# Second-layer attention: earlier evacuation of the first eight heads and an output projection moved inside the head loop, gathered in one PSUM bank

A Trainium2 kernel in raw Bass, reviewed for correctness before it was run.

## The reference

~~~python
import numpy as np
import jax
import jax.numpy as jnp
def _softmax(x, axis=-1):
    return jax.nn.softmax(x, axis=axis)
def _gelu(x):
    return jax.nn.gelu(x, approximate=True)
def _silu(x):
    return jax.nn.silu(x)
def _sigmoid(x):
    return jax.nn.sigmoid(x)
def _layernorm(x, axis=-1, eps=1e-05):
    m = jnp.mean(x, axis=axis, keepdims=True)
    v = jnp.var(x, axis=axis, keepdims=True)
    return (x - m) / jnp.sqrt(v + eps)
def _scatter_add(tgt, idx, src, axis=0):
    return tgt.at[idx].add(src)
def _segment_sum(src, seg, n):
    return jax.ops.segment_sum(src, seg, n)
kernel_name = 'mk_recurrent_d2_jaxref_r8_cbe195'
def setup_inputs(seed: int=0):
    np.random.seed(seed)
    _w = jnp.asarray
    def _L0_attn_setup():
        import jax, jax.numpy as jnp
        import numpy as np
        H, P, N, G, K, CS = (64, 64, 128, 8, 4, 32)
        EMB = 256
        INTER = H * P
        CONV_DIM = INTER + 2 * G * N
        PROJ = INTER + CONV_DIM + H
        EPS = 1e-06
        def _segsum(x):
            L = x.shape[-1]
            lo = jnp.tril(jnp.ones((L, L), bool), -1)
            cum = jnp.cumsum(jnp.where(lo, x[..., None], 0.0), axis=-2)
            return jnp.where(jnp.tril(jnp.ones((L, L), bool)), cum, -jnp.inf)
        def _ssd(input_states, in_proj_w, conv_w, conv_b, dt_bias, A_log, D, norm_w, out_proj_w):
            b, s, _ = input_states.shape
            proj = input_states @ in_proj_w.T
            gate = proj[..., :INTER]
            h_BC = proj[..., INTER:INTER + CONV_DIM]
            dt = proj[..., INTER + CONV_DIM:]
            xc = jnp.transpose(h_BC, (0, 2, 1))
            yc = jax.lax.conv_general_dilated(xc, conv_w, (1,), [(K - 1, 0)], feature_group_count=CONV_DIM, dimension_numbers=('NCH', 'OIH', 'NCH'))
            h_BC = jax.nn.silu(jnp.transpose(yc + conv_b[None, :, None], (0, 2, 1)))
            hidden = h_BC[..., :INTER]
            Bx = h_BC[..., INTER:INTER + G * N]
            Cx = h_BC[..., INTER + G * N:]
            A = -jnp.exp(A_log)
            dt2 = jax.nn.softplus(dt + dt_bias)
            hid = hidden.reshape(b, s, H, P)
            pad = (CS - s % CS) % CS
            total = s + pad
            n_c = total // CS
            def padseq(t):
                return jnp.pad(t, [(0, 0), (0, pad)] + [(0, 0)] * (t.ndim - 2))
            D_res = padseq(hid) * D[None, None, :, None]
            hid_c = padseq(hid * dt2[..., None]).reshape(b, n_c, CS, H, P)
            rep = H // G
            B_c = padseq(jnp.tile(Bx.reshape(b, s, G, N), (1, 1, rep, 1))).reshape(b, n_c, CS, H, N)
            C_c = padseq(jnp.tile(Cx.reshape(b, s, G, N), (1, 1, rep, 1))).reshape(b, n_c, CS, H, N)
            A_c = jnp.transpose(padseq(A * dt2).reshape(b, n_c, CS, H), (0, 3, 1, 2))
            A_cum = jnp.cumsum(A_c, axis=-1)
            L = jnp.exp(_segsum(A_c))
            Gm = jnp.einsum('bcihn,bcjhn->bcijh', C_c, B_c)
            M = Gm * jnp.transpose(L, (0, 2, 3, 4, 1))
            Yd = jnp.einsum('bcijh,bcjhp->bcihp', M, hid_c)
            decay = jnp.exp(A_cum[..., -1:] - A_cum)
            B_dec = B_c * jnp.transpose(decay, (0, 2, 3, 1))[..., None]
            state = jnp.einsum('bclhn,bclhp->bchpn', B_dec, hid_c)
            Sd_out = jnp.exp(A_cum)
            Yoff = jnp.einsum('bclhn,bchpn->bclhp', C_c, state) * jnp.transpose(Sd_out, (0, 2, 3, 1))[..., None]
            y = (Yd + Yoff + D_res.reshape(b, n_c, CS, H, P)).reshape(b, total, H, P)[:, :s]
            y = y.reshape(b, s, INTER)
            yg = y * jax.nn.silu(gate)
            var = jnp.mean(yg * yg, axis=-1, keepdims=True)
            normed = norm_w * (yg * jax.lax.rsqrt(var + EPS))
            return normed @ out_proj_w.T
        key = jax.random.key(seed)
        ks = jax.random.split(key, 4)
        return {'input_states': jax.random.normal(ks[0], (1, 512, EMB), jnp.float32), 'in_proj_w': jax.random.normal(ks[1], (PROJ, EMB), jnp.float32) * 0.02, 'conv_w': jax.random.normal(ks[2], (CONV_DIM, 1, K), jnp.float32) * 0.1, 'conv_b': jnp.zeros((CONV_DIM,), jnp.float32), 'dt_bias': jnp.ones((H,), jnp.float32), 'A_log': jnp.log(jnp.arange(1, H + 1, dtype=jnp.float32)), 'D': jnp.ones((H,), jnp.float32), 'norm_w': jnp.ones((INTER,), jnp.float32), 'out_proj_w': jax.random.normal(ks[3], (EMB, INTER), jnp.float32) * 0.02}
    _L0_attn_in = _L0_attn_setup()
    def _L0_ffn_setup():
        import jax, jax.numpy as jnp
        import numpy as np
        TOPK = 2
        key = jax.random.key(seed)
        ks = jax.random.split(key, 6)
        B, T, H, S, r, ad = (2, 512, 256, 32, 16, 32)
        h = jax.random.normal(ks[0], (B, T, H), dtype=jnp.float32)
        Wr = jax.random.normal(ks[1], (S, H), dtype=jnp.float32) * 0.02
        U = jax.random.normal(ks[2], (S, H, r), dtype=jnp.float32) * 0.02
        V = jax.random.normal(ks[3], (S, r, H), dtype=jnp.float32) * 0.02
        attr = jax.random.normal(ks[4], (S, ad), dtype=jnp.float32) * 0.02
        Wa = jax.random.normal(ks[5], (1, ad), dtype=jnp.float32) * 0.02
        return {'h': h, 'Wr': Wr, 'U': U, 'V': V, 'attr': attr, 'Wa': Wa}
    _L0_ffn_in = _L0_ffn_setup()
    def _L1_attn_setup():
        import jax, jax.numpy as jnp
        import numpy as np
        D_MODEL = 256
        NUM_HEADS = 16
        HEAD_DIM = D_MODEL // NUM_HEADS
        B, T = (4, 256)
        key = jax.random.key(seed)
        ks = jax.random.split(key, 9)
        s = 1.0 / np.sqrt(D_MODEL)
        inp = {'x': jax.random.normal(ks[0], (B, T, D_MODEL), dtype=jnp.float32)}
        for i, name in enumerate(['q', 'k', 'v', 'o']):
            inp[f'W{name}'] = jax.random.uniform(ks[1 + 2 * i], (D_MODEL, D_MODEL), minval=-s, maxval=s, dtype=jnp.float32)
            inp[f'b{name}'] = jax.random.uniform(ks[2 + 2 * i], (D_MODEL,), minval=-s, maxval=s, dtype=jnp.float32)
        return inp
    _L1_attn_in = _L1_attn_setup()
    def _L1_ffn_setup():
        import jax, jax.numpy as jnp
        import numpy as np
        def _sparsify_2to4(h):
            B, S, I = h.shape
            g = h.reshape(B, S, I // 4, 4)
            a = jnp.abs(g)
            _, idx = jax.lax.top_k(a, 2)
            pos = jnp.arange(4)
            mask = (pos == idx[..., 0:1]) | (pos == idx[..., 1:2])
            return (g * mask.astype(g.dtype)).reshape(B, S, I)
        key = jax.random.key(seed)
        k1, k2, k3, k4 = jax.random.split(key, 4)
        B, S, H, I = (4, 256, 256, 1024)
        x = jax.random.normal(k1, (B, S, H), dtype=jnp.float32)
        w_gate = jax.random.normal(k2, (H, I), dtype=jnp.float32) / np.sqrt(H)
        w_up = jax.random.normal(k3, (H, I), dtype=jnp.float32) / np.sqrt(H)
        w_down = jax.random.normal(k4, (I, H), dtype=jnp.float32) / np.sqrt(I)
        return {'x': x, 'w_gate': w_gate, 'w_up': w_up, 'w_down': w_down}
    _L1_ffn_in = _L1_ffn_setup()
    _d = {'L0_attn_input_states': _L0_attn_in['input_states'], 'L0_attn_in_proj_w': _L0_attn_in['in_proj_w'], 'L0_attn_conv_w': _L0_attn_in['conv_w'], 'L0_attn_conv_b': _L0_attn_in['conv_b'], 'L0_attn_dt_bias': _L0_attn_in['dt_bias'], 'L0_attn_A_log': _L0_attn_in['A_log'], 'L0_attn_D': _L0_attn_in['D'], 'L0_attn_norm_w': _L0_attn_in['norm_w'], 'L0_attn_out_proj_w': _L0_attn_in['out_proj_w'], 'L0_ffn_Wr': _L0_ffn_in['Wr'], 'L0_ffn_U': _L0_ffn_in['U'], 'L0_ffn_V': _L0_ffn_in['V'], 'L0_ffn_attr': _L0_ffn_in['attr'], 'L0_ffn_Wa': _L0_ffn_in['Wa'], 'L1_attn_Wq': _L1_attn_in['Wq'], 'L1_attn_bq': _L1_attn_in['bq'], 'L1_attn_Wk': _L1_attn_in['Wk'], 'L1_attn_bk': _L1_attn_in['bk'], 'L1_attn_Wv': _L1_attn_in['Wv'], 'L1_attn_bv': _L1_attn_in['bv'], 'L1_attn_Wo': _L1_attn_in['Wo'], 'L1_attn_bo': _L1_attn_in['bo'], 'L1_ffn_w_gate': _L1_ffn_in['w_gate'], 'L1_ffn_w_up': _L1_ffn_in['w_up'], 'L1_ffn_w_down': _L1_ffn_in['w_down']}
    _x0 = _d['L0_attn_input_states']
    _d['L0_attn_input_states'] = jax.random.normal(jax.random.fold_in(jax.random.key(seed), 1), (4, 256, 256), dtype=_x0.dtype)
    del _x0
    return _d
def reference(L0_attn_input_states, L0_attn_in_proj_w, L0_attn_conv_w, L0_attn_conv_b, L0_attn_dt_bias, L0_attn_A_log, L0_attn_D, L0_attn_norm_w, L0_attn_out_proj_w, L0_ffn_Wr, L0_ffn_U, L0_ffn_V, L0_ffn_attr, L0_ffn_Wa, L1_attn_Wq, L1_attn_bq, L1_attn_Wk, L1_attn_bk, L1_attn_Wv, L1_attn_bv, L1_attn_Wo, L1_attn_bo, L1_ffn_w_gate, L1_ffn_w_up, L1_ffn_w_down):
    def _L0_attn_ref(input_states, in_proj_w, conv_w, conv_b, dt_bias, A_log, D, norm_w, out_proj_w):
        import jax, jax.numpy as jnp
        import numpy as np
        H, P, N, G, K, CS = (64, 64, 128, 8, 4, 32)
        EMB = 256
        INTER = H * P
        CONV_DIM = INTER + 2 * G * N
        PROJ = INTER + CONV_DIM + H
        EPS = 1e-06
        def _segsum(x):
            L = x.shape[-1]
            lo = jnp.tril(jnp.ones((L, L), bool), -1)
            cum = jnp.cumsum(jnp.where(lo, x[..., None], 0.0), axis=-2)
            return jnp.where(jnp.tril(jnp.ones((L, L), bool)), cum, -jnp.inf)
        def _ssd(input_states, in_proj_w, conv_w, conv_b, dt_bias, A_log, D, norm_w, out_proj_w):
            b, s, _ = input_states.shape
            proj = input_states @ in_proj_w.T
            gate = proj[..., :INTER]
            h_BC = proj[..., INTER:INTER + CONV_DIM]
            dt = proj[..., INTER + CONV_DIM:]
            xc = jnp.transpose(h_BC, (0, 2, 1))
            yc = jax.lax.conv_general_dilated(xc, conv_w, (1,), [(K - 1, 0)], feature_group_count=CONV_DIM, dimension_numbers=('NCH', 'OIH', 'NCH'))
            h_BC = jax.nn.silu(jnp.transpose(yc + conv_b[None, :, None], (0, 2, 1)))
            hidden = h_BC[..., :INTER]
            Bx = h_BC[..., INTER:INTER + G * N]
            Cx = h_BC[..., INTER + G * N:]
            A = -jnp.exp(A_log)
            dt2 = jax.nn.softplus(dt + dt_bias)
            hid = hidden.reshape(b, s, H, P)
            pad = (CS - s % CS) % CS
            total = s + pad
            n_c = total // CS
            def padseq(t):
                return jnp.pad(t, [(0, 0), (0, pad)] + [(0, 0)] * (t.ndim - 2))
            D_res = padseq(hid) * D[None, None, :, None]
            hid_c = padseq(hid * dt2[..., None]).reshape(b, n_c, CS, H, P)
            rep = H // G
            B_c = padseq(jnp.tile(Bx.reshape(b, s, G, N), (1, 1, rep, 1))).reshape(b, n_c, CS, H, N)
            C_c = padseq(jnp.tile(Cx.reshape(b, s, G, N), (1, 1, rep, 1))).reshape(b, n_c, CS, H, N)
            A_c = jnp.transpose(padseq(A * dt2).reshape(b, n_c, CS, H), (0, 3, 1, 2))
            A_cum = jnp.cumsum(A_c, axis=-1)
            L = jnp.exp(_segsum(A_c))
            Gm = jnp.einsum('bcihn,bcjhn->bcijh', C_c, B_c)
            M = Gm * jnp.transpose(L, (0, 2, 3, 4, 1))
            Yd = jnp.einsum('bcijh,bcjhp->bcihp', M, hid_c)
            decay = jnp.exp(A_cum[..., -1:] - A_cum)
            B_dec = B_c * jnp.transpose(decay, (0, 2, 3, 1))[..., None]
            state = jnp.einsum('bclhn,bclhp->bchpn', B_dec, hid_c)
            Sd_out = jnp.exp(A_cum)
            Yoff = jnp.einsum('bclhn,bchpn->bclhp', C_c, state) * jnp.transpose(Sd_out, (0, 2, 3, 1))[..., None]
            y = (Yd + Yoff + D_res.reshape(b, n_c, CS, H, P)).reshape(b, total, H, P)[:, :s]
            y = y.reshape(b, s, INTER)
            yg = y * jax.nn.silu(gate)
            var = jnp.mean(yg * yg, axis=-1, keepdims=True)
            normed = norm_w * (yg * jax.lax.rsqrt(var + EPS))
            return normed @ out_proj_w.T
        return _ssd(input_states, in_proj_w, conv_w, conv_b, dt_bias, A_log, D, norm_w, out_proj_w)
    def _L0_ffn_ref(h, Wr, U, V, attr, Wa):
        import jax, jax.numpy as jnp
        import numpy as np
        TOPK = 2
        S = Wr.shape[0]
        sc = jnp.einsum('bth,sh->bts', h, Wr)
        _, idx = jax.lax.top_k(sc, TOPK)
        m = jax.nn.one_hot(idx, S, dtype=sc.dtype).sum(axis=-2)
        g = jax.nn.softmax(sc, axis=-1) * m
        g = g / (g.sum(axis=-1, keepdims=True) + 1e-08)
        hU = jnp.einsum('bth,shr->btsr', h, U)
        out = jnp.einsum('bts,btsr,srh->bth', g, hU, V)
        aw = jax.nn.sigmoid(attr @ Wa[0])
        gate = (g @ aw)[..., None]
        return out * (0.9 + 0.2 * gate)
    def _L1_attn_ref(x, Wq, bq, Wk, bk, Wv, bv, Wo, bo):
        import jax, jax.numpy as jnp
        import numpy as np
        D_MODEL = 256
        NUM_HEADS = 16
        HEAD_DIM = D_MODEL // NUM_HEADS
        B, T = (4, 256)
        Bx, Tx, _ = x.shape
        H, Dh = (NUM_HEADS, HEAD_DIM)
        q = (x @ Wq.T + bq).reshape(Bx, Tx, H, Dh).transpose(0, 2, 1, 3)
        k = (x @ Wk.T + bk).reshape(Bx, Tx, H, Dh).transpose(0, 2, 1, 3)
        v = (x @ Wv.T + bv).reshape(Bx, Tx, H, Dh).transpose(0, 2, 1, 3)
        scale = 1.0 / np.sqrt(Dh).astype(np.float32)
        scores = jnp.einsum('bhqd,bhkd->bhqk', q, k) * scale
        attn = jax.nn.softmax(scores, axis=-1)
        out = jnp.einsum('bhqk,bhkd->bhqd', attn, v)
        out = out.transpose(0, 2, 1, 3).reshape(Bx, Tx, H * Dh)
        return out @ Wo.T + bo
    def _L1_ffn_ref(x, w_gate, w_up, w_down):
        import jax, jax.numpy as jnp
        import numpy as np
        def _sparsify_2to4(h):
            B, S, I = h.shape
            g = h.reshape(B, S, I // 4, 4)
            a = jnp.abs(g)
            _, idx = jax.lax.top_k(a, 2)
            pos = jnp.arange(4)
            mask = (pos == idx[..., 0:1]) | (pos == idx[..., 1:2])
            return (g * mask.astype(g.dtype)).reshape(B, S, I)
        h = jax.nn.silu(jnp.einsum('bsh,hi->bsi', x, w_gate)) * jnp.einsum('bsh,hi->bsi', x, w_up)
        h_sparse = _sparsify_2to4(h)
        return jnp.einsum('bsi,ih->bsh', h_sparse, w_down)
    x = L0_attn_input_states
    xn = _layernorm(x, axis=-1)
    s = _L0_attn_ref(xn, L0_attn_in_proj_w, L0_attn_conv_w, L0_attn_conv_b, L0_attn_dt_bias, L0_attn_A_log, L0_attn_D, L0_attn_norm_w, L0_attn_out_proj_w)
    g = _silu(_L0_ffn_ref(xn, L0_ffn_Wr, L0_ffn_U, L0_ffn_V, L0_ffn_attr, L0_ffn_Wa))
    x = x + s * g
    xn = _layernorm(x, axis=-1)
    s = _L1_attn_ref(xn, L1_attn_Wq, L1_attn_bq, L1_attn_Wk, L1_attn_bk, L1_attn_Wv, L1_attn_bv, L1_attn_Wo, L1_attn_bo)
    g = _silu(_L1_ffn_ref(xn, L1_ffn_w_gate, L1_ffn_w_up, L1_ffn_w_down))
    x = x + s * g
    return x
_drawn_inputs = setup_inputs
def setup_inputs(seed=0):
    import zlib
    import numpy as np
    out = dict(_drawn_inputs(seed))
    spreads = {'L0_attn_conv_b': (0.0, 0.68),
     'L0_attn_dt_bias': (1.0, 0.6),
     'L0_attn_D': (1.0, 0.6),
     'L0_attn_norm_w': (1.0, 0.6)}
    factors = {'L0_attn_in_proj_w': 4.705,
     'L0_attn_conv_w': 8.0,
     'L0_attn_A_log': 8.0,
     'L0_attn_out_proj_w': 4.657,
     'L0_ffn_Wr': 4.837,
     'L0_ffn_U': 4.661,
     'L0_ffn_V': 4.671,
     'L0_ffn_attr': 22.513,
     'L0_ffn_Wa': 8.0,
     'L1_attn_Wq': 8.0,
     'L1_attn_bq': 8.0,
     'L1_attn_Wk': 8.0,
     'L1_attn_bk': 64.0,
     'L1_attn_Wv': 7.737,
     'L1_attn_bv': 8.0,
     'L1_attn_Wo': 5.661,
     'L1_attn_bo': 21.792,
     'L1_ffn_w_gate': 4.058,
     'L1_ffn_w_up': 3.796,
     'L1_ffn_w_down': 3.793}
    for name, (base, spread) in spreads.items():
        noise = np.random.default_rng([zlib.crc32(name.encode()), seed]).standard_normal(out[name].shape)
        drawn = base * np.exp(spread * noise) if base else spread * noise
        out[name] = jnp.asarray(drawn.astype(out[name].dtype))
    for name, factor in factors.items():
        out[name] = (out[name] * factor).astype(out[name].dtype)
    return out
~~~

## The kernel before

This version passed the check below.

Parts that the change does not touch are left out, as marked.

~~~python
from contextlib import ExitStack
import concourse.bass as bass
from concourse import mybir
F32 = mybir.dt.float32
BF16 = mybir.dt.bfloat16
F16 = mybir.dt.float16
U32 = mybir.dt.uint32
ALU = mybir.AluOpType
ACT = mybir.ActivationFunctionType
AX = mybir.AxisListType
P = 128
TOK, BATCH, SEQ, EMB = 1024, 4, 256, 256
TT = TOK // P
KE = EMB // P
HALF = TOK // 2
HT = HALF // P
HEADS, HD, STATE, GROUPS, TAPS, CS = 64, 64, 128, 8, 4, 32
INTER = HEADS * HD
CT = INTER // P
CONV = INTER + 2 * GROUPS * STATE
CONV_T = CONV // P
PROJ = INTER + CONV + HEADS
EXPERTS, RANK = 32, 16
AH, AD = 16, 16
FF = 1024
FT = FF // P
LN_EPS, RMS_EPS = 1e-5, 1e-6
X_SCALE, W_SCALE = 2048.0, 64.0
UNSCALE = 1.0 / (X_SCALE * W_SCALE)
P_SCALE = 32768.0
def build(nc, t_in, out):
    ctx = ExitStack()
    with ctx:
        def sb(name, shape, dt=F32):
            return ctx.enter_context(nc.sbuf_tensor(name, shape, dt))
        def sem(name):
            return ctx.enter_context(nc.semaphore(name))
        bank = [ctx.enter_context(nc.psum_tensor(f"bank{i}", [P, 512], F32)) for i in range(8)]
# ... lines 39 to 90 left out
        AREA = 16640
# ... lines 92 to 265 left out
        NJ = CT // 4
        block = ctx.enter_context(nc.Block())
        @block.sync
        def _(sp_):
# ... lines 270 to 285 left out
            for g in range(GROUPS):
# ... lines 287 to 291 left out
                if g == 3:
# ... lines 293 to 296 left out
                    sp_.dma_start(wv, t_in["wv"].rearrange("(k p) e -> p k e", p=P)).then_inc(attn_in, 16)
                    sp_.dma_start(wo[:, :, :], t_in["wo"]).then_inc(attn_in, 16)
                    sp_.dma_start(bq[:, :], t_in["bq"]).then_inc(attn_in, 16)
                    sp_.dma_start(bk[:, :], t_in["bk"]).then_inc(attn_in, 16)
                    sp_.dma_start(bv[:, :], t_in["bv"].partition_broadcast(P)).then_inc(attn_in, 16)
                    sp_.dma_start(bo[:, :], t_in["bo"].partition_broadcast(P)).then_inc(attn_in, 16)
            for half in range(2):
                with sp_.Fori(0, NJ) as j:
                    for s in range(4):
                        sp_.wait_ge(wl_ready, 4 * j + (s + half * CT + GROUPS - 3))
                        sp_.dma_start(wring[:, s, 0, :, :], win_dram[:, :, bass.ds(j * (4 * P) + (INTER + s * P), P)]).then_inc(w_in[s], 16)
                        sp_.dma_start(wring[:, s, 1, :, :], win_dram[:, :, bass.ds(j * (4 * P) + s * P, P)]).then_inc(w_in[s], 16)
            sp_.wait_ge(out_done, 2 * CT)
            sp_.dma_start(big[:, 0:2048].rearrange("p (k c) -> p k c", k=KE),
# ... lines 311 to 315 left out
            for h in range(2):
                sp_.wait_ge(y_ready, 2 * h + 2)
                sp_.dma_start(out_dram[:, h * HT:(h + 1) * HT, :], s1[:, h * HT:(h + 1) * HT, :]).then_inc(y_out, 16)
            sp_.wait_ge(y_out, 32)
        @block.gpsimd
        def _(pool):
# ... lines 322 to 336 left out
            pool.tensor_tensor(dd[:, :, :], diag[:, None, :].broadcast_to([P, HEADS, CS]),
                               d_row[:, :, None].broadcast_to([P, HEADS, CS]), ALU.mult).then_inc(pool_const, 1)
            pool.wait_ge(bcp_done, 4)
            hi_part(2, 0, 32)
# ... lines 341 to 356 left out
            def m_first(half, p, n):
                pool.wait_ge(exp_done, n + 1)
                e = decay[:, half * HT:(half + 1) * HT, bass.ds(4 * p, 4)]
                pool.tensor_tensor(e2, e2, e[:, :, :, None].broadcast_to([P, HT, 4, CS]), ALU.mult).then_inc(e2d_ready, 1)
            def m_last(half, p, n):
                pool.wait_ge(m_g, n + 1)
                e = dts[:, half * HT:(half + 1) * HT, bass.ds(4 * p, 4)]
                pool.tensor_tensor(ms, ms, e[:, :, :, None].broadcast_to([P, HT, 4, CS]), ALU.mult).then_inc(m_dt, 1)
                pool.wait_ge(m_dt, n + 1)
                if not isinstance(n, int) or n > 0:
                    pool.wait_ge(mb_ready, n)
                d = dd[:, bass.ds(4 * p, 4), :]
                pool.tensor_tensor(mc, ms, d[:, None, :, :].broadcast_to([P, HT, 4, CS]), ALU.add).then_inc(m_ready, 1)
            def add_square(half, n, s):
                pool.wait_ge(sq_ready, n + 1)
                pool.wait_ge(ssq_done, n + 1)
                pool.tensor_tensor(ssq[:, half, :], ssq[:, half, :], sq[s % 2], ALU.add).then_inc(ssq_done, 1)
            mask_a(0, 0).then_inc(r1_ready, 1)
            pool.wait_ge(decay_ready, 1)
            pool.wait_ge(attn_in, 16 * 8)
            pool.tensor_tensor(wqk16[:, 0, :, :, :].rearrange("p w k c -> p (w k c)"), wqk.rearrange("p w k c -> p (w k c)"),
                               w_scale[:, :].broadcast_to([P, 2 * KE * 4 * P]), ALU.mult).then_inc(attn_hi, 1)
            pool.tensor_tensor(wv16[:, 0, :, :], wv, w_scale[:, :, None].broadcast_to([P, KE, EMB]), ALU.mult).then_inc(attn_hi, 1)
            m_first(0, 0, 0)
            pool.wait_ge(seg_done, 1)
# ... lines 382 to 426 left out
            with pool.Fori(0, 2) as hf:
                for gt in range(2):
                    b = u = 2 * hf + gt
                    for h in range(AH):
                        if h >= 2:
                            pool.wait_ge(pT_done, b * AH + h - 1)
                        pool.wait_ge(rden_ready, b * AH + h + 1)
                        pool.tensor_tensor(pn[h % 2], pr[h % 2], rden[:, :, h, None].broadcast_to([P, 2, SEQ]), ALU.mult)\
                            .then_inc(pn_ready, 1)
# ... lines 436 to 440 left out
                        if h == 9:
                            pool.tensor_tensor(win[2], beats[1], beats[2], ALU.add).then_inc(ff_step, 1)
                        if h == 10:
                            pool.wait_ge(cmp_done, 6 * u + 5)
                            pool.tensor_tensor(win[3], beats[3], beats[4], ALU.add).then_inc(ff_step, 1)
                        if h == 11:
                            pool.wait_ge(ff_step, 2 * u + 2)
                            pool.tensor_tensor(win[0], win[0], beats[3], ALU.add).then_inc(wins_ready, 1)
                        if h == 12:
                            pool.tensor_tensor(win[1], win[1], beats[4], ALU.add).then_inc(wins_ready, 1)
                        if h == 13:
                            pool.wait_ge(cmp_done, 6 * u + 6)
                            pool.tensor_tensor(win[2], beats[5], win[2], ALU.subtract).then_inc(wins_ready, 1)
                        if h == 14:
                            pool.tensor_tensor(win[3], win[3], beats[5], ALU.add).then_inc(wins_ready, 1)
        @block.scalar
        def _(act):
# ... lines 458 to 465 left out
            act.wait_ge(act_step, 2)
            act.activation(sp[1], sp[1], ACT.Exp, scale=-1.0).then_inc(act_step, 1)
            act.wait_ge(const_in, 16 * 18)
            act.activation(a_row[:, :], a_row[:, :], ACT.Exp).then_inc(act_step, 1)
# ... lines 470 to 474 left out
            act.activation(pe_, pe_, ACT.Exp).then_inc(act_step, 1)
            act.activation(aw[:, :], aw[:, :], ACT.Exp, scale=-1.0).then_inc(act_step, 1)
            def exps(n):
                act.wait_ge(seg_done, n + 1)
# ... lines 479 to 501 left out
            for g in range(GROUPS + 1):
                for u in range(4):
# ... lines 504 to 507 left out
                    if g < TT and u == 1:
                        act.wait_ge(huT_done, g + 1)
                        act.activation(huT[g % 2], bank[7][:, :], ACT.Copy).then_inc(huT_ready, 1)
                if g == 0:
                    exps(0)
# ... lines 513 to 517 left out
            def first_tap(c, n):
# ... lines 519 to 521 left out
                act.activation(cv[0], bank[0][:, :], ACT.Identity, scale=conv_w[:, bass.ds(c, 1), TAPS - 1],
                               bias=conv_b[:, bass.ds(c, 1)]).then_inc(tap_done, 1)
            def silu_gate(n, s):
                act.wait_ge(gate_done, n + 1)
                act.activation(sg[s % 2], bank[1][:, :], ACT.Silu, scale=UNSCALE).then_inc(sg_ready, 1)
            def silu_hidden(n):
                act.wait_ge(conv_done, n + 1)
                act.activation(hs, cv[0], ACT.Silu).then_inc(hs_ready, 1)
            def place(n, q):
# ... lines 531 to 535 left out
                for r in range(4):
                    last = act.activation(mb[32 * r:32 * r + 32, q % 2, :, :, 32 * r:32 * r + 32],
                                          mc[32 * r:32 * r + 32, :, :, :], ACT.Copy)
                last.then_inc(mb_ready, 1)
            def square(n, s):
# ... lines 541 to 566 left out
            for half in range(2):
                body(half, 0, False)
                with act.Fori(1, NJ - 1) as j:
                    body(half, j, False)
                body(half, NJ - 1, True)
            square(2 * CT - 1, 3)
            act.wait_ge(ss_done, 1)
            act.activation(rstd[:, :], bank[0][:, 0:TT], ACT.Sqrt, scale=1.0 / INTER, bias=eps_rms[:, :]).then_inc(act_step, 1)
            act.wait_ge(dve_step, 4)
            act.activation(sd[:, :], mv[:, :, 1], ACT.Sqrt, bias=eps_ln[:, :]).then_inc(act_step, 1)
            act.wait_ge(xT_done, 2)
            for i in range(4):
                act.activation(x16[0][:, i // 2, (i % 2) * HALF:(i % 2 + 1) * HALF], bank[i][:, :], ACT.Copy, scale=X_SCALE)\
                    .then_inc(xh_ready, 1)
            act.wait_ge(attn_in, 16 * 8)
            act.mul(q_lo[:, :], mix[:, 1:2], 0.25 * UNSCALE)
            act.mul(bq4[:, :], bq[:, :], 0.25).then_inc(act_step, 1)
            act.wait_ge(act_step, 10)
            act.mul(bq_lo[:, :], bq4[:, :], mix[:, 1:2]).then_inc(act_step, 1)
            act.wait_ge(act_step, 11)
            with act.Fori(0, 2) as hf:
                for gt in range(2):
                    b = u = 2 * hf + gt
                    for i in range(4):
                        act.wait_ge(qkv_done, 5 * b + i + 1)
                        for n in range(2):
                            c = 2 * (i % 2) + n
                            src = bank[i % 3][:, n * SEQ:(n + 1) * SEQ]
                            if i < 2:
                                act.activation(q16[:, c, :], src, ACT.Identity, scale=0.25 * UNSCALE, bias=bq4[:, c:c + 1])
                                last = act.activation(qk32[i % 2][:, n, :], src, ACT.Identity, scale=q_lo[:, :], bias=bq_lo[:, c:c + 1])
                            else:
                                last = act.activation(k16[:, 0, c, :], src, ACT.Identity, scale=UNSCALE, bias=bk[:, c:c + 1])
                        last.then_inc(qk_read, 1)
                    for m in range(4):
                        act.wait_ge(gate_up_done, 8 * u + m + 1)
                        act.activation(sgu[m], bank[(4, 5, 3, 2)[m]][:, :], ACT.Silu, scale=UNSCALE).then_inc(sgu_ready, 1)
                    for h in range(AH + 3):
                        if h >= 3:
                            act.wait_ge(pT_done, b * AH + h - 2)
                            act.activation(pT[(h - 3) % 2][:, 0, :, :].rearrange("p k q -> p (k q)"), turn_bank(h - 3), ACT.Copy,
                                           scale=P_SCALE)\
                                .then_inc(pTh_ready, 1)
                        if h < AH:
                            act.wait_ge(mx_ready, b * AH + h + 1)
                            if h >= 2:
                                act.wait_ge(pn_ready, b * AH + h - 1)
                            for q in range(2):
                                last = act.activation(pr[h % 2][:, q, :], bank[h % 2][:, q * SEQ:(q + 1) * SEQ], ACT.Exp,
                                                      bias=nmx[:, h, q:q + 1], accum_out=den[:, q, h:h + 1])
                            last.then_inc(p_ready, 1)
                        if h in (2, 3, 4, 5):
                            m = h - 2
                            act.wait_ge(hm_ready, 4 * u + m + 1)
                            act.activation(ha[:, m, :], hm[:, m, :], ACT.Abs).then_inc(ha_ready, 1)
                    for i in range(2):
                        act.wait_ge(pv_done, b * AH + 8 * i + 8)
                        act.activation(oT[:, 2 * i:2 * i + 2, :].rearrange("p n q -> p (n q)"), bank[3 + i][:, :], ACT.Copy,
                                       scale=1.0 / P_SCALE)\
                            .then_inc(oT_ready, 1)
                act.wait_ge(kept_used, 2 * hf + 2)
                for i in range(2):
                    act.activation(g1[i], bank[6 + i][:, :], ACT.Silu).then_inc(g1_ready, 1)
        @block.vector
        def _(dve):
            steps = [0]
            def link(ins):
                ins.then_inc(chain, 1)
                steps[0] += 1
                dve.wait_ge(chain, steps[0])
            dve.memset(eps_ln[:, :], LN_EPS)
            link(dve.memset(eps_rms[:, :], RMS_EPS))
            def ln_stats():
                for t in range(TT):
                    link_last = dve.bn_stats(stats[:, t, :], x[:, t, :])
                link(link_last)
                for t in range(TT):
                    link_last = dve.bn_aggr(mv[:, t, :], stats[:, t, :])
                link_last.then_inc(dve_step, 1)
            def lo_part(slot, raw_slot, w):
                dve.wait_ge(wh_ready, w + 1)
                dve.scalar_tensor_tensor(wt16[:, slot, 1, :, :, :].rearrange("p a k c -> p (a k c)"),
                                         wring[:, raw_slot, :, :, :].rearrange("p a k c -> p (a k c)"), W_SCALE,
                                         wt16[:, slot, 0, :, :, :].rearrange("p a k c -> p (a k c)"),
# ... lines 651 to 682 left out
            dve.scalar_tensor_tensor(sp[0], bank[4][:, :].rearrange("p (t h) -> p t h", t=TT), UNSCALE,
                                     dt_bias[:, None, :].broadcast_to([P, TT, HEADS]), ALU.mult, ALU.add).then_inc(dve_step, 1)
            lo_part(1, 1, 1)
            dve.wait_ge(act_step, 3)
            dve.tensor_scalar(sp[2], sp[1], 1.0, None, ALU.add).then_inc(dve_step, 1)
            dve.wait_ge(dve_step, 3)
            link(dve.tensor_scalar(adt[:, :, :], sp[2], -1.0, 1e-30, ALU.add, ALU.max))
            link(dve.reciprocal(dts[:, :, :], adt[:, :, :]))
            link(dve.tensor_tensor(dts[:, :, :], dts[:, :, :], sp[1], ALU.mult))
# ... lines 692 to 694 left out
            link(dve.tensor_tensor(adt[:, :, :], adt[:, :, :], sp[1], ALU.mult))
            link(dve.tensor_tensor(dts[:, :, :], dts[:, :, :], adt[:, :, :], ALU.add))
            link(dve.scalar_tensor_tensor(dts[:, :, :], sp[0], 0.0, dts[:, :, :], ALU.max, ALU.add))
            link(dve.tensor_scalar(a_row[:, :], a_row[:, :], -1.0, None, ALU.mult))
            dve.tensor_tensor(adt[:, :, :], dts[:, :, :], a_row[:, None, :].broadcast_to([P, TT, HEADS]),
                              ALU.mult).then_inc(adt_ready, 1)
            dve.wait_ge(sc_done, 1)
# ... lines 702 to 735 left out
            def weigh_experts(t):
                dve.wait_ge(hu_done, t + 1)
                dve.tensor_tensor(hug[t % 2].rearrange("p (s r) -> p s r", s=EXPERTS),
                                  bank[6][:, :].rearrange("p (s r) -> p s r", s=EXPERTS),
                                  pe_[:, t, :, None].broadcast_to([P, EXPERTS, RANK]), ALU.mult).then_inc(hug_ready, 1)
            def conv(dst, src, w, last_sem):
                d = dst.rearrange("p (b t) -> p b t", b=2)
# ... lines 743 to 773 left out
            def hidden_conv(c, n, beside=None):
                dve.wait_ge(tap_done, n + 1)
                k = 0
                for ins in conv(cv[0], bank[0][:, :], lambda k: conv_w[:, bass.ds(c, 1), k], conv_done):
                    k += 1
                    ins.then_inc(conv_step, 1)
# ... lines 780 to 786 left out
            def m_sum(n):
                dve.wait_ge(e2d_ready, n + 1)
                dve.wait_ge(m_ready, n)
                dve.tensor_tensor(ms, e1, e2, ALU.add).then_inc(m_add, 1)
            def m_times_g(n, q, half):
                dve.wait_ge(m_add, n + 1)
# ... lines 793 to 819 left out
                    if split_next and s % 2 == 0:
                        lo_part(s % 2, (s + 2) % 4, n + 2 + GROUPS)
                    gated(n, s)
                    if half == 1 and isinstance(j, int) and c == 0:
                        keep_sums(0)
            for half in range(2):
                body(half, 0, False)
                with dve.Fori(1, NJ - 1) as j:
                    body(half, j, False)
                body(half, NJ - 1, True)
            keep_sums(1)
            dve.wait_ge(act_step, 8)
            link(dve.reciprocal(rstd[:, :], rstd[:, :]))
            dve.wait_ge(gff_ready, TT)
            for t in range(TT):
                last = dve.scalar_tensor_tensor(s0[:, t, :], s0[:, t, :], rstd[:, t:t + 1], gff[:, t, :], ALU.mult, ALU.mult)
            link(last)
            link(dve.tensor_tensor(x[:, :, :], x[:, :, :], s0[:, :, :], ALU.add))
            ln_stats()
            dve.wait_ge(act_step, 9)
            ln_apply()
            x_lo(1)
            ff_lo(0)
            ff_lo(1)
            dve.wait_ge(down_in, 16)
            pairs = [(0, 1), (0, 2), (1, 2), (0, 3), (1, 3), (2, 3)]
            keep = ((2.0, ALU.is_ge), (1.0, ALU.is_ge), (0.0, ALU.is_ge), (1.0, ALU.is_le))
            with dve.Fori(0, 2) as hf:
                for gt in range(2):
                    b = u = 2 * hf + gt
                    for i in range(4):
                        n = 2 * (i % 2)
                        dve.wait_ge(qk_read, 4 * b + i + 1)
                        if i >= 2:
                            dve.wait_ge(qk_ready, 4 * b + i - 1)
                            for m in range(2):
                                last = dve.tensor_scalar(qk32[i % 2][:, m, :], bank[i % 3][:, m * SEQ:(m + 1) * SEQ], UNSCALE,
                                                         bk[:, n + m:n + m + 1], ALU.mult, ALU.add)
                            last.then_inc(k32_ready, 1)
                            dve.wait_ge(k32_ready, 2 * b + i - 1)
                        if i < 2:
                            d = q16[:, n:n + 2, :]
                            ins = dve.scalar_tensor_tensor(d, d, mix[:, 0:1], qk32[i % 2], ALU.mult, ALU.add)
                        else:
                            ins = dve.tensor_tensor(k16[:, 1, n:n + 2, :], qk32[i % 2], k16[:, 0, n:n + 2, :], ALU.subtract)
                        ins.then_inc(qk_ready, 1)
                    dve.wait_ge(qkv_done, 5 * b + 5)
                    dve.scalar_tensor_tensor(v32.rearrange("p k h d -> p k (h d)"), bank[1][:, :].rearrange("p (k e) -> p k e", k=2),
                                             UNSCALE, bv[:, None, :].broadcast_to([P, 2, EMB]), ALU.mult, ALU.add).then_inc(v_step, 1)
                    dve.wait_ge(v_step, 2 * b + 1)
                    dve.tensor_copy(v16[:, :, :, 0, :], v32).then_inc(v_step, 1)
                    dve.wait_ge(v_step, 2 * b + 2)
                    dve.tensor_tensor(v16[:, :, :, 1, :], v32, v16[:, :, :, 0, :], ALU.subtract).then_inc(v_ready, 1)
                    def feed_forward(h):
# ... lines 874 to 877 left out
                                .then_inc(hm_ready, 1)
                        for i in range(6):
                            if h == (4, 5, 6, 7, 8, 9)[i]:
                                dve.wait_ge(ha_ready, 4 * u + pairs[i][1] + 1)
                                dve.tensor_tensor(beats[i], ha[:, pairs[i][0], :], ha[:, pairs[i][1], :], ALU.is_ge).then_inc(cmp_done, 1)
                        for m, at_h in enumerate((13, 14, 15, 16)):
                            if h == at_h:
                                dve.wait_ge(wins_ready, 4 * u + m + 1)
                                dve.scalar_tensor_tensor(hk[:, m, :], win[m], keep[m][0], hm[:, m, :], keep[m][1], ALU.mult)\
                                    .then_inc(hk_ready, 1)
                    for h in range(AH + 3):
                        if 1 <= h <= AH:
                            dve.wait_ge(p_ready, b * AH + h)
                            dve.reciprocal(rden[:, :, h - 1], den[:, :, h - 1]).then_inc(rden_ready, 1)
                        if h < AH:
                            dve.wait_ge(s_done, b * AH + h + 1)
                            dve.tensor_reduce(nmx[:, h, :], bank[h % 2][:, :].rearrange("p (q k) -> p q k", q=2),
                                              AX.X, ALU.max, negate=True).then_inc(mx_ready, 1)
                        if h >= 3:
                            dve.wait_ge(pTh_ready, b * AH + h - 2)
                            hi, lo = [pT[(h - 3) % 2][:, i, :, :].rearrange("p k q -> p (k q)") for i in range(2)]
                            dve.scalar_tensor_tensor(lo, turn_bank(h - 3), P_SCALE, hi, ALU.mult, ALU.subtract).then_inc(pT_ready, 1)
                        feed_forward(h)
                    dve.wait_ge(wo_done, b + 1)
                    for q in range(2):
                        last = dve.tensor_tensor(s1[:, bass.ds(hf * HT + 2 * gt + q, 1), :].rearrange("p a e -> p (a e)"),
                                                 bank[q][:, 0:EMB], bo[:, :], ALU.add)
                    last.then_inc(s1_ready, 1)
                for i in range(2):
                    dve.wait_ge(g1_ready, 2 * hf + i + 1)
                    dve.wait_ge(s1_ready, 2 * hf + 2)
                    s = s1[:, bass.ds(hf * HT + 2 * i, 2), :]
                    dve.tensor_tensor(s, s, g1[i].rearrange("p (t e) -> p t e", t=2), ALU.mult).then_inc(fin_step, 1)
                    dve.wait_ge(fin_step, 2 * hf + i + 1)
                    dve.tensor_tensor(s, s, x[:, bass.ds(hf * HT + 2 * i, 2), :], ALU.add).then_inc(y_ready, 1)
        @block.tensor
        def _(pe):
            def ln_transposes(n):
                for t in range(TT):
                    pe.wait_ge(ln_tile, n * TT + t + 1)
                    for k in range(KE):
                        last = pe.transpose(bank[2 * k + t // HT][:, (t % HT) * P:(t % HT + 1) * P],
                                            xn[:, t, k * P:(k + 1) * P], ident[:, :])
                last.then_inc(xT_done, 1)
            pe.wait_ge(const_in, 16 * 18)
            ln_transposes(0)
            def product(dst, left, right):
                for k in range(KE):
                    for i, (a, b) in enumerate(((0, 0), (0, 1), (1, 0))):
                        last = pe.matmul(dst, left(a, k), right(b, k), start=(k == 0 and i == 0), stop=(k == KE - 1 and i == 2))
                return last
            def x_cols(c0, n):
                return lambda i, k: x16[i][:, k, c0:c0 + n] if isinstance(c0, int) else x16[i][:, k, bass.ds(c0, n)]
            pe.wait_ge(x16_ready, 4)
            pe.wait_ge(early16, 1)
# ... lines 933 to 939 left out
            def segments(n):
# ... lines 941 to 946 left out
                pe.matmul(bank[4][:, :].rearrange("p (a i) -> p a i", i=CS), ident_b[:, :],
                          future[:, None, :].broadcast_to([P, 16, CS]), start=False, stop=True)
                for part in range(3):
                    last = pe.matmul(bank[5][:, :], chunk[:, :], r[part], start=(part == 0), stop=(part == 2))
# ... lines 951 to 971 left out
            def g_product(g):
# ... lines 973 to 976 left out
                for t in range(TT):
                    last = pe.matmul(bank[4 + t // HT][:, (t % HT) * P:(t % HT + 1) * P], bt[g % 2][:, t * P:(t + 1) * P],
                                     ct[g % 2][:, t * P:(t + 1) * P], start=True, stop=True)
                last.then_inc(g_done, 1)
            def project(i, s, half, done):
# ... lines 982 to 1060 left out
            for half in range(2):
                body(half, 0, False)
                with pe.Fori(1, NJ - 1) as j:
                    body(half, j, False)
                body(half, NJ - 1, True)
            project_out(CT - 1, 2 * CT - 1, 3)
            pe.wait_ge(ssq_done, 2 * CT + 1)
            for t in range(TT):
                last = pe.matmul(bank[0][:, t:t + 1], ssq[:, t // HT, (t % HT) * P:(t % HT + 1) * P], ones[:, 0:1],
                                 start=True, stop=True)
            last.then_inc(ss_done, 1)
            pe.wait_ge(act_step, 8)
# ... lines 1073 to 1075 left out
            with pe.Fori(0, 2) as hf:
                zero_sums()
                for gt in range(2):
                    b = u = 2 * hf + gt
                    x0 = hf * HALF + gt * SEQ
                    def gate(m):
                        product(bank[(4, 5, 3, 2)[m]][:, :], lambda i, k: wgu16[:, i, 0, k, m, gt, :], x_cols(hf * HALF, HALF))\
                            .then_inc(gate_up_done, 1)
                    def up(m):
                        if m < 2:
                            pe.wait_ge(sgu_ready, 4 * u + m + 1)
                        else:
                            pe.wait_ge(hm_ready, 4 * u + m - 1)
                        product(bank[4 + m % 2][:, :], lambda i, k: wgu16[:, i, 1, k, m, gt, :], x_cols(hf * HALF, HALF))\
                            .then_inc(gate_up_done, 1)
                    def down(m):
                        pe.wait_ge(hk_ready, 4 * u + m + 1)
                        for t in range(HT):
                            last = pe.matmul(bank[6 + t // 2][:, (t % 2) * EMB:(t % 2 + 1) * EMB], hk[:, m, t * P:(t + 1) * P],
                                             w_down[:, m, gt, :], start=False, stop=False, skip_group_check=True)
                        if m == 3:
                            last.then_inc(kept_used, 1)
                    def scores(h):
                        r, n = h % 4, h // 4
                        if h >= 2:
                            pe.wait_ge(p_ready, b * AH + h - 1)
                        for q in range(2):
                            for i in range(2):
# ... lines 1104 to 1107 left out
                    def turn(h):
                        pe.wait_ge(pn_ready, b * AH + h + 1)
                        if h == 5:
                            pe.wait_ge(hm_ready, 4 * u + 4)
                        elif h >= 1:
                            pe.wait_ge(pT_ready, b * AH + (h if h < 5 else h - 1))
                        for k in range(2):
                            for q in range(2):
                                last = pe.transpose(turn_bank(h)[:, (2 * k + q) * P:(2 * k + q + 1) * P],
                                                    pn[h % 2][:, q, k * P:(k + 1) * P], ident[:, :])
                        last.then_inc(pT_done, 1)
                    def weigh(h):
                        r, n = h % 4, h // 4
                        if h == 8:
                            pe.wait_ge(hm_ready, 4 * u + 4)
                        pe.wait_ge(pT_ready, b * AH + h + 1)
                        for i in range(2):
                            for k in range(2):
                                last = pe.matmul(bank[3 + n // 2][32 * r:32 * r + 32, (n % 2) * SEQ:(n % 2 + 1) * SEQ],
                                                 v16[:, k, h, :, :].rearrange("p s d -> p (s d)"), pT[h % 2][:, i, k, :],
                                                 start=(i == 0 and k == 0), stop=(i == 1 and k == 1), skip_group_check=True)
                        last.then_inc(pv_done, 1)
                    for i in range(4):
                        if i == 3:
                            pe.wait_ge(qk_read, 4 * b + 1)
                        for n in range(2):
                            c0 = (2 * (i % 2) + n) * P
                            last = product(bank[i % 3][:, n * SEQ:(n + 1) * SEQ],
                                           lambda part, k: wqk16[:, part, i // 2, k, c0:c0 + P], x_cols(x0, SEQ))
                        last.then_inc(qkv_done, 1)
                    pe.wait_ge(qk_read, 4 * b + 2)
                    for i in range(2):
                        last = product(bank[1][:, i * EMB:(i + 1) * EMB], x_cols(x0 + i * P, P), lambda part, k: wv16[:, part, k, :])
                    last.then_inc(qkv_done, 1)
                    pe.wait_ge(ff16, 1)
                    gate(0)
                    gate(1)
                    pe.wait_ge(qk_ready, 4 * b + 4)
                    scores(0)
                    gate(2)
                    gate(3)
                    pe.wait_ge(v_ready, b + 1)
                    pe.wait_ge(ff16, 2)
                    for i in range(AH + 3):
                        if i + 1 < AH:
                            scores(i + 1)
                        if i < 4:
                            up(i)
                        if i == 2:
                            pe.wait_ge(sgu_ready, 4 * u + 4)
                        if 2 <= i <= AH + 1:
                            turn(i - 2)
                        if i >= 3:
                            weigh(i - 3)
                        if i >= 15:
                            down(i - 15)
                    for n in range(4):
                        if n % 2 == 0:
                            pe.wait_ge(oT_ready, 2 * b + n // 2 + 1)
                        for q in range(2):
                            last = pe.matmul(bank[q][:, 0:EMB], oT[:, n, q * P:(q + 1) * P], wo[:, n, :],
                                             start=(n == 0), stop=(n == 3))
                    last.then_inc(wo_done, 1)
                    pe.wait_ge(s1_ready, b + 1)
                pe.wait_ge(g1_ready, 2 * hf + 2)
_F32_INS = {
    "x": (TOK, EMB), "w_in": (EMB, PROJ), "w_out": (INTER, EMB), "conv_w": (P, CONV_T, TAPS), "conv_b": (P, CONV_T),
    "norm_w": (P, CT), "dt_bias": (1, HEADS), "a_log": (1, HEADS), "d": (1, HEADS), "w_router": (EMB, EXPERTS),
    "w_a": (1, EXPERTS), "attr": (1, EXPERTS * EXPERTS), "w_u": (EMB, EXPERTS * RANK), "w_v": (EXPERTS * RANK, EMB),
    "wq": (EMB, 2 * EMB), "wk": (EMB, 2 * EMB), "wv": (EMB, EMB), "wo": (P, 4, EMB), "bq": (P, 4), "bk": (P, 4),
    "bv": (1, EMB), "bo": (1, EMB), "w_gate": (EMB, FF), "w_up": (EMB, FF), "w_down": (FF, EMB),
}
_CONST_INS = {"ident": (P, P), "later": (P, P), "diag": (P, CS), "expert_no": (P, EXPERTS), "mix": (P, 2)}
_BF16_INS = {"later_b": (P, P), "chunk": (P, P), "upto": (P, CS), "future": (P, CS), "ident_b": (P, P)}
def kernel(**inputs):
    import ml_dtypes
    import numpy as np
    import concourse.bacc as bacc
    from concourse.bass_utils import run_bass_kernel_spmd as run
    a = {k: np.asarray(v) for k, v in inputs.items()}
    m, f = "L0_attn_", "L0_ffn_"
    q, w = "L1_attn_", "L1_ffn_"
    def twice(w, axis):
        return np.repeat(np.expand_dims(w, axis + 1), 2, axis + 1)
    by_member = np.arange(FF).reshape(FF // 4, 4).T.reshape(-1)
    data = {
        "x": a[m + "input_states"].reshape(TOK, EMB),
        "w_in": a[m + "in_proj_w"].T,
# ... lines 1196 to 1206 left out
        "w_v": a[f + "V"].reshape(EXPERTS * RANK, EMB),
        "wq": twice(a[q + "Wq"].T.reshape(EMB, AH, AD), 1), "wk": twice(a[q + "Wk"].T.reshape(EMB, AH, AD), 1),
        "wv": a[q + "Wv"].T, "wo": twice(a[q + "Wo"].T.reshape(4, 4, AD, EMB), 1).transpose(1, 2, 3, 0, 4),
        "bq": twice(a[q + "bq"].reshape(4, 4, AD), 1).transpose(1, 2, 3, 0),
        "bk": twice(a[q + "bk"].reshape(4, 4, AD), 1).transpose(1, 2, 3, 0),
        "bv": a[q + "bv"].reshape(1, EMB), "bo": a[q + "bo"].reshape(1, EMB),
        "w_gate": a[w + "w_gate"][:, by_member], "w_up": a[w + "w_up"][:, by_member],
        "w_down": a[w + "w_down"][by_member, :],
# ... lines 1215 to 1222 left out
    data["diag"] = (k % CS == i).astype(np.float32)
    data["expert_no"] = np.broadcast_to(np.arange(EXPERTS, dtype=np.float32), (P, EXPERTS))
    first = np.arange(P) % (2 * AD) < AD
    data["mix"] = np.stack([np.where(first, 1.0, -1.0), np.where(first, 0.0, 1.0)], 1).astype(np.float32)
# ... lines 1227 to 1230 left out
    for name, shape in {**_F32_INS, **_CONST_INS, **_BF16_INS}.items():
        arrays[name + "_dram"] = np.ascontiguousarray(data[name]).reshape(shape)
        dt = BF16 if name in _BF16_INS else F32
        aps[name] = nc.dram_tensor(name + "_dram", shape, dt, kind="ExternalInput").ap()
    out = nc.dram_tensor("out_dram", (TOK, EMB), F32, kind="ExternalOutput").ap()
# ... lines 1236 to 1239 left out
~~~

## The change

The output projection of the second attention layer used to run as a tail after all sixteen heads, into banks 0 and 1, with TensorE then waiting for VectorE's bias add. The change copies heads 0 to 7 out of bank 3 at head step 11 and issues the first two projection steps at head steps 12 and 13, so only the last two remain in the tail. Both query tiles now gather in the two halves of bank 3, so VectorE adds the bias in one instruction. The wait on that add moves down to just before the next `gate(2)`, and one extra `s1_ready` increment makes the first trip's wait pass.

~~~diff
--- before.py
+++ after.py
@@ -600,8 +600,13 @@
                         last.then_inc(qk_read, 1)
                     for m in range(4):
                         act.wait_ge(gate_up_done, 8 * u + m + 1)
                         act.activation(sgu[m], bank[(4, 5, 3, 2)[m]][:, :], ACT.Silu, scale=UNSCALE).then_inc(sgu_ready, 1)
+                    def heads_out(i):
+                        act.wait_ge(pv_done, b * AH + 8 * i + 8)
+                        act.activation(oT[:, 2 * i:2 * i + 2, :].rearrange("p n q -> p (n q)"), bank[3 + i][:, :], ACT.Copy,
+                                       scale=1.0 / P_SCALE)\
+                            .then_inc(oT_ready, 1)
                     for h in range(AH + 3):
                         if h >= 3:
                             act.wait_ge(pT_done, b * AH + h - 2)
                             act.activation(pT[(h - 3) % 2][:, 0, :, :].rearrange("p k q -> p (k q)"), turn_bank(h - 3), ACT.Copy,
@@ -614,17 +619,15 @@
                             for q in range(2):
                                 last = act.activation(pr[h % 2][:, q, :], bank[h % 2][:, q * SEQ:(q + 1) * SEQ], ACT.Exp,
                                                       bias=nmx[:, h, q:q + 1], accum_out=den[:, q, h:h + 1])
                             last.then_inc(p_ready, 1)
+                        if h == 11:
+                            heads_out(0)
                         if h in (2, 3, 4, 5):
                             m = h - 2
                             act.wait_ge(hm_ready, 4 * u + m + 1)
                             act.activation(ha[:, m, :], hm[:, m, :], ACT.Abs).then_inc(ha_ready, 1)
-                    for i in range(2):
-                        act.wait_ge(pv_done, b * AH + 8 * i + 8)
-                        act.activation(oT[:, 2 * i:2 * i + 2, :].rearrange("p n q -> p (n q)"), bank[3 + i][:, :], ACT.Copy,
-                                       scale=1.0 / P_SCALE)\
-                            .then_inc(oT_ready, 1)
+                    heads_out(1)
                 act.wait_ge(kept_used, 2 * hf + 2)
                 for i in range(2):
                     act.activation(g1[i], bank[6 + i][:, :], ACT.Silu).then_inc(g1_ready, 1)
         @block.vector
@@ -840,8 +843,9 @@
             ln_apply()
             x_lo(1)
             ff_lo(0)
             ff_lo(1)
+            dve.memset(nmx, 0.0).then_inc(s1_ready, 1)
             dve.wait_ge(down_in, 16)
             pairs = [(0, 1), (0, 2), (1, 2), (0, 3), (1, 3), (2, 3)]
             keep = ((2.0, ALU.is_ge), (1.0, ALU.is_ge), (0.0, ALU.is_ge), (1.0, ALU.is_le))
             with dve.Fori(0, 2) as hf:
@@ -898,15 +902,13 @@
                             hi, lo = [pT[(h - 3) % 2][:, i, :, :].rearrange("p k q -> p (k q)") for i in range(2)]
                             dve.scalar_tensor_tensor(lo, turn_bank(h - 3), P_SCALE, hi, ALU.mult, ALU.subtract).then_inc(pT_ready, 1)
                         feed_forward(h)
                     dve.wait_ge(wo_done, b + 1)
-                    for q in range(2):
-                        last = dve.tensor_tensor(s1[:, bass.ds(hf * HT + 2 * gt + q, 1), :].rearrange("p a e -> p (a e)"),
-                                                 bank[q][:, 0:EMB], bo[:, :], ALU.add)
-                    last.then_inc(s1_ready, 1)
+                    dve.tensor_tensor(s1[:, bass.ds(hf * HT + 2 * gt, 2), :], bank[3][:, :].rearrange("p (q e) -> p q e", q=2),
+                                      bo[:, None, :].broadcast_to([P, 2, EMB]), ALU.add).then_inc(s1_ready, 1)
                 for i in range(2):
                     dve.wait_ge(g1_ready, 2 * hf + i + 1)
-                    dve.wait_ge(s1_ready, 2 * hf + 2)
+                    dve.wait_ge(s1_ready, 2 * hf + 3)
                     s = s1[:, bass.ds(hf * HT + 2 * i, 2), :]
                     dve.tensor_tensor(s, s, g1[i].rearrange("p (t e) -> p t e", t=2), ALU.mult).then_inc(fin_step, 1)
                     dve.wait_ge(fin_step, 2 * hf + i + 1)
                     dve.tensor_tensor(s, s, x[:, bass.ds(hf * HT + 2 * i, 2), :], ALU.add).then_inc(y_ready, 1)
@@ -1138,13 +1140,22 @@
                     pe.wait_ge(qk_read, 4 * b + 2)
                     for i in range(2):
                         last = product(bank[1][:, i * EMB:(i + 1) * EMB], x_cols(x0 + i * P, P), lambda part, k: wv16[:, part, k, :])
                     last.then_inc(qkv_done, 1)
+                    def project_heads(n):
+                        if n % 2 == 0:
+                            pe.wait_ge(oT_ready, 2 * b + n // 2 + 1)
+                        for q in range(2):
+                            last = pe.matmul(bank[3][:, q * EMB:(q + 1) * EMB], oT[:, n, q * P:(q + 1) * P], wo[:, n, :],
+                                             start=(n == 0), stop=(n == 3), skip_group_check=True)
+                        if n == 3:
+                            last.then_inc(wo_done, 1)
                     pe.wait_ge(ff16, 1)
                     gate(0)
                     gate(1)
                     pe.wait_ge(qk_ready, 4 * b + 4)
                     scores(0)
+                    pe.wait_ge(s1_ready, b + 1)
                     gate(2)
                     gate(3)
                     pe.wait_ge(v_ready, b + 1)
                     pe.wait_ge(ff16, 2)
@@ -1158,18 +1169,14 @@
                         if 2 <= i <= AH + 1:
                             turn(i - 2)
                         if i >= 3:
                             weigh(i - 3)
+                        if i in (12, 13):
+                            project_heads(i - 12)
                         if i >= 15:
                             down(i - 15)
-                    for n in range(4):
-                        if n % 2 == 0:
-                            pe.wait_ge(oT_ready, 2 * b + n // 2 + 1)
-                        for q in range(2):
-                            last = pe.matmul(bank[q][:, 0:EMB], oT[:, n, q * P:(q + 1) * P], wo[:, n, :],
-                                             start=(n == 0), stop=(n == 3))
-                    last.then_inc(wo_done, 1)
-                    pe.wait_ge(s1_ready, b + 1)
+                    project_heads(2)
+                    project_heads(3)
                 pe.wait_ge(g1_ready, 2 * hf + 2)
 _F32_INS = {
     "x": (TOK, EMB), "w_in": (EMB, PROJ), "w_out": (INTER, EMB), "conv_w": (P, CONV_T, TAPS), "conv_b": (P, CONV_T),
     "norm_w": (P, CT), "dt_bias": (1, HEADS), "a_log": (1, HEADS), "d": (1, HEADS), "w_router": (EMB, EXPERTS),
~~~

## The check

The check is the build for the chip, then a run in the instruction-level simulator with its race detector on. The run must end, and the outputs must be finite and agree with the reference within bounds. The ways it can end:

A. it passes
B. a data race: two accesses to the same memory (SBUF, PSUM or DRAM) that nothing orders, a PSUM bank conflict among them
C. a semaphore race: a wait that different increments can meet, or an increment or clear that is not ordered with a wait and can change what the wait sees
D. deadlock or hang: instructions wait on each other for ever, whether the build finds the cycle, the simulator stops, or the run times out
E. NaN or inf turns up in an output or on the way
F. wrong values: finite, but they differ from the reference by more than the check allows
G. a read of memory that was never written or still holds another tile's data, or an access out of bounds
H. the build refuses the kernel: no space, an operand or instruction that the hardware rules do not allow, or a check of the builder such as low-precision accumulation
I. the chip stops the program with an error

## The review, before the run

**Bank 3, ownership.** In order, bank 3 holds `gate(2)`, `weigh(0..7)`, the projection, and then the next trip's `gate(2)`.
- Silu's read of `gate(2)` is closed by `pe.wait_ge(sgu_ready, 4 * u + 4)` at i == 2, before `weigh(0)` at i == 3.
- `heads_out(0)` reads after `pv_done` reaches 16b+8, which is `weigh(7)` at i == 10. `project_heads(0)` then waits for `oT_ready` 2b+1. Heads 8 to 15 go to bank 4.
- VectorE reads after `wo_done` b+1, and the next `gate(2)` waits for `s1_ready` b+1. No collision found.

**`s1_ready` counts.** The memset gives 1 and the four adds bring it to 5. TensorE waits for 1, 2, 3, 4, so trip b sees the add of trip b-1. VectorE's `2 * hf + 3` asks for 3 and 5, both right. Only VectorE increments it.

**Banks 0 and 1 without the tail wait.** They now end a trip holding scores 14 and 15. `turn(15)` waits for `pn_ready`, which follows `rden_ready`, `p_ready` and `mx_ready`. Both readers are therefore done before the next q/k products. `weigh(15)` waits for the last `pT_ready`, which frees the turn banks. `project_heads(2)` waits for the read of bank 4 before the next `gate(0)`.

**`oT`.** Halves 0:2 and 2:4 are disjoint. The next trip's `heads_out(0)` waits for a `pv_done` that TensorE issues after the previous trip's `project_heads(3)`. Safe.

**Deadlock.** At h == 11 ScalarE issues pTh for turn 8 and exp 11, then waits for `weigh(7)`. That needs only `pT_ready` 16b+8, which VectorE gives at h == 10. TensorE at i == 12 needs exp 11, issued before `heads_out(0)`. No cycle.

**Shapes.** `[P, 2, EMB]` matches on all three operands of the merged add, and `bo` broadcasts as `bv` already does.

**The memset of `nmx`.** Later reductions rewrite it, so its values are harmless. Its address may be shared with other data in lines not shown, which leaves a small race risk.

**Least trusted: the accumulation flags in `project_heads`.** The old code put q = 0 and q = 1 in separate banks. Now both are in bank 3, columns 0:256 and 256:512 on the same partitions. The loop has n outside and q inside, with `start=(n == 0)` for both. The Trainium skill's PSUM page says a starting matmul clears the written bits over the whole 2 KiB bank in the quadrants it writes, not just over its own columns. Tracing one trip:

- n=0, q=0, start: columns 0:256 are written and their bits set.
- n=0, q=1, start: every bit in the bank is cleared, then columns 256:512 are written and set. The data of 0:256 stays, but its bits are now clear.
- n=1, q=0, no start: the bits are clear, so it overwrites. The n=0 product is lost.
- n=1, q=1: the bits are set, so it adds. Steps n=2 and n=3 add in both halves.

So q = 0 ends as n=1+2+3 and q = 1 as n=0+1+2+3. The first 128 tokens of each 256-token sequence, 512 of 1024, lose heads 0 to 3 of 16 from the projection. The product with `g1` and the residual add carry this to the output as a large finite error.

No other line repairs it. `weigh` and `product` use half banks too, but each group finishes before the next one starts. `down` shares banks through `zero_sums()` and `start=False`. Here `skip_group_check=True` turns off the group check that might have objected. Starting only at n == 0 and q == 0 would be right, since q = 1 would find clear bits and overwrite.

The bytes are all written and the accesses ordered, so neither NaN nor a race should come first.

Chances: A 9%, B 4%, C 1%, D 2%, E 1%, F 79%, G 1%, H 2%, I 1%.

Forecast: F

## The result

The version gave wrong values.

~~~text
output 0 (4, 256, 256): relative error 3.553e-01 (under 2e-2 is asked for); farthest at (2, 67, 190): 2185.22900390625 for 5749.8837890625
~~~

## The repair

A later version passed the same check. Against the failing version:

~~~diff
--- before.py
+++ after.py
@@ -1140,19 +1140,19 @@
                     pe.wait_ge(qk_read, 4 * b + 2)
                     for i in range(2):
                         last = product(bank[1][:, i * EMB:(i + 1) * EMB], x_cols(x0 + i * P, P), lambda part, k: wv16[:, part, k, :])
                     last.then_inc(qkv_done, 1)
                     def project_heads(n):
                         if n % 2 == 0:
                             pe.wait_ge(oT_ready, 2 * b + n // 2 + 1)
                         for q in range(2):
                             last = pe.matmul(bank[3][:, q * EMB:(q + 1) * EMB], oT[:, n, q * P:(q + 1) * P], wo[:, n, :],
-                                             start=(n == 0), stop=(n == 3), skip_group_check=True)
+                                             start=(n == 0 and q == 0), stop=(n == 3), skip_group_check=True)
                         if n == 3:
                             last.then_inc(wo_done, 1)
                     pe.wait_ge(ff16, 1)
                     gate(0)
                     gate(1)
                     pe.wait_ge(qk_ready, 4 * b + 4)
                     scores(0)
                     pe.wait_ge(s1_ready, b + 1)
                     gate(2)
~~~

## Why

**The fault.** `project_heads` gathers both query tiles in bank 3: q = 0 in columns 0:256 and q = 1 in columns 256:512, on the same 128 partitions. The n loop is outside and the q loop inside, so two accumulation groups are open in one bank at once. The flag was `start=(n == 0)`, which makes both groups begin with a starting matmul.

The Trainium skill's PSUM page states that such a matmul clears the written bits of the whole 2 KiB bank over the quadrants it writes, and leaves the data alone. Each `project_heads` matmul writes all 128 partitions, so all four quadrants are cleared. One trip then runs as follows:

- n=0, q=0 (start): columns 0:256 are written and their bits set.
- n=0, q=1 (start): all bits of the bank are cleared, then columns 256:512 are written and set. The n=0 product still lies in 0:256, but its bits are clear.
- n=1, q=0 (no start): the bits are clear, so the n=1 product overwrites the n=0 product.
- n=1, q=1: the bits are set, so it adds. For n=2 and n=3 both halves add.

The q = 0 half ends as n=1+2+3, and the q = 1 half is complete. `wo` is packed four heads to an n, so the first 128 tokens of every 256-token sequence lose heads 0 to 3. VectorE adds `bo`, multiplies by `g1` and adds `x`, so the loss reaches the output as a finite error.

The code before was safe because its tail wrote `bank[q][:, 0:EMB]`. Each group had a bank to itself.

**The message.** The farthest element is at (2, 67, 190). Token 67 is below 128, so it belongs to q = 0, as the account requires.

The size fits too. If the error is a ratio of root-sum-square norms, the four n carry equal, independent energy, and the projection dominates the output, then losing one n of four on half the tokens gives sqrt(1/4 · 1/2) ≈ 0.354. The tool reports 3.553e-01. This is an estimate under those assumptions, not a proof.

**The repair.** It changes one expression, to `start=(n == 0 and q == 0)`. The first matmul clears the bank. The n=0, q=1 matmul then finds clear bits in 256:512, overwrites what `weigh` left there, and sets the bits. It leaves the bits of 0:256 set, so n=1, q=0 adds.

This is a cure and silences nothing: the check compares values with the reference, and `skip_group_check=True` stands unchanged in both versions.

**What has nothing to do with it.** These stay as they were in the version that passed:

- `heads_out(0)` at `h == 11`
- the `nmx` memset with its `s1_ready` increment
- the moved `pe.wait_ge(s1_ready, b + 1)`
- the wait on `2 * hf + 3`
- the merged bias add

**Not settled.** Only the farthest element is printed, so that all wrong tokens lie in q = 0 was not shown by a run. Putting q outside and n inside within one uninterrupted block would also keep the groups apart, but it would lose the early issue at steps 12 and 13 (not run). Whether a group check would have objected without `skip_group_check=True` is not shown (not run).

## On a chip

Yes, it would do harm: the chip would drop the n=0 product of the q = 0 half in the same way and raise no error. This rests on the Trainium skill's PSUM page, which reports as measured on trn2 that a second starting matmul in the same bank and quadrant makes the first group's next matmul overwrite its partial sum. The kernel itself was not run on a chip.

## The review in hindsight

The review was right in both cause and letter. The deciding step was to write out the matmuls of `project_heads` in issue order, q inside n, and follow the written bits of each half of bank 3. That trace gave "q = 0 ends as n=1+2+3" and named the affected tokens as the first 128 of each sequence. The farthest element, at token 67 of sequence 2, lies among them.

It also compared the new code with the neighbours that share half banks safely. `product` and `weigh` finish one group before starting the next, and `down` never starts at all after `zero_sums()`. That comparison separated this use from the legal ones. The starting condition it proposed is the one in the repair.

Its remaining doubt, the address of `nmx`, was left open with a small chance. The repaired version keeps that memset and passes, so the doubt did not matter here.

## What to carry to other kernels

When a change moves accumulators from separate PSUM banks into parts of one bank, list the matmuls in issue order and check that no start flag falls inside another group that is still open in the same bank and quadrants. Disjoint columns do not protect a group, because on trn2 a starting matmul clears the written bits of the whole bank over the quadrants it writes. For interleaved groups on disjoint columns, unless they all add onto zeros written first (as `down` does after `zero_sums()`), check that in each bank and quadrant the groups write, the start is on the first matmul issued there and on no later one of these groups; the later groups' first matmuls then find bits that this start cleared, and overwrite. A quadrant that the starting matmul does not write keeps its old bits. Look hardest where a group check is switched off, since such a loss gives finite wrong sums and no error.
